# The attention-times-values matmuls on TensorE are issued in two parts per group, one after each half of the group's score work

A Trainium2 kernel in raw Bass, reviewed for correctness before it was run.

## The reference

~~~python
import numpy as np
import jax
import jax.numpy as jnp
def _softmax(x, axis=-1):
    return jax.nn.softmax(x, axis=axis)
def _gelu(x):
    return jax.nn.gelu(x, approximate=True)
def _silu(x):
    return jax.nn.silu(x)
def _sigmoid(x):
    return jax.nn.sigmoid(x)
def _layernorm(x, axis=-1, eps=1e-05):
    m = jnp.mean(x, axis=axis, keepdims=True)
    v = jnp.var(x, axis=axis, keepdims=True)
    return (x - m) / jnp.sqrt(v + eps)
def _scatter_add(tgt, idx, src, axis=0):
    return tgt.at[idx].add(src)
def _segment_sum(src, seg, n):
    return jax.ops.segment_sum(src, seg, n)
kernel_name = 'mk_seq_postln_d1_jaxref_r8_549e9b'
def setup_inputs(seed: int=0):
    np.random.seed(seed)
    _w = jnp.asarray
    def _L0_attn_setup():
        import jax, jax.numpy as jnp
        import numpy as np
        HEAD_NUM = 16
        NEG_BIG = 1000000.0
        key = jax.random.key(seed)
        ks = jax.random.split(key, 5)
        E = 128
        B, S = (1, 512)
        x = jax.random.normal(ks[0], (B, S, E), dtype=jnp.float32)
        W1 = jax.random.normal(ks[1], (E, 3 * E), dtype=jnp.float32) * (1.0 / np.sqrt(E))
        b1 = jax.random.normal(ks[2], (3 * E,), dtype=jnp.float32) * 0.02
        Wp = jax.random.normal(ks[3], (E, E), dtype=jnp.float32) * (1.0 / np.sqrt(E))
        bp = jax.random.normal(ks[4], (E,), dtype=jnp.float32) * 0.02
        return {'x': x, 'W1': W1, 'b1': b1, 'Wp': Wp, 'bp': bp}
    _L0_attn_in = _L0_attn_setup()
    def _L0_ffn_setup():
        import jax, jax.numpy as jnp
        import numpy as np
        DIM = 128
        def _reference_tuple_inner(x, W_r, W_k, W_v, mu_r, mu_k):
            B, T, C = x.shape
            x_prev = jnp.concatenate([jnp.zeros((B, 1, C), x.dtype), x[:, :-1, :]], axis=1)
            xr = mu_r * x + (1.0 - mu_r) * x_prev
            xk = mu_k * x + (1.0 - mu_k) * x_prev
            r = jax.nn.sigmoid(jnp.einsum('btc,dc->btd', xr, W_r))
            k = jnp.einsum('btc,dc->btd', xk, W_k)
            k_act = jnp.square(jax.nn.relu(k))
            out = r * jnp.einsum('btc,dc->btd', k_act, W_v)
            new_state = x[:, -1, :]
            return (out, new_state)
        key = jax.random.key(seed)
        ks = jax.random.split(key, 6)
        B, T, C = (8, 256, DIM)
        x = jax.random.normal(ks[0], (B, T, C), dtype=jnp.float32)
        s = 1.0 / np.sqrt(C)
        W_r = jax.random.uniform(ks[1], (C, C), jnp.float32, -s, s)
        W_k = jax.random.uniform(ks[2], (C, C), jnp.float32, -s, s)
        W_v = jax.random.uniform(ks[3], (C, C), jnp.float32, -s, s)
        mu_r = jax.random.uniform(ks[4], (C,), jnp.float32)
        mu_k = jax.random.uniform(ks[5], (C,), jnp.float32)
        return {'x': x, 'W_r': W_r, 'W_k': W_k, 'W_v': W_v, 'mu_r': mu_r, 'mu_k': mu_k}
    _L0_ffn_in = _L0_ffn_setup()
    _d = {'L0_attn_x': _L0_attn_in['x'], 'L0_attn_W1': _L0_attn_in['W1'], 'L0_attn_b1': _L0_attn_in['b1'], 'L0_attn_Wp': _L0_attn_in['Wp'], 'L0_attn_bp': _L0_attn_in['bp'], 'L0_ffn_W_r': _L0_ffn_in['W_r'], 'L0_ffn_W_k': _L0_ffn_in['W_k'], 'L0_ffn_W_v': _L0_ffn_in['W_v'], 'L0_ffn_mu_r': _L0_ffn_in['mu_r'], 'L0_ffn_mu_k': _L0_ffn_in['mu_k']}
    _x0 = _d['L0_attn_x']
    _d['L0_attn_x'] = jax.random.normal(jax.random.fold_in(jax.random.key(seed), 1), (16, 512, 128), dtype=_x0.dtype)
    del _x0
    return _d
def reference(L0_attn_x, L0_attn_W1, L0_attn_b1, L0_attn_Wp, L0_attn_bp, L0_ffn_W_r, L0_ffn_W_k, L0_ffn_W_v, L0_ffn_mu_r, L0_ffn_mu_k):
    def _L0_attn_ref(x, W1, b1, Wp, bp):
        import jax, jax.numpy as jnp
        import numpy as np
        HEAD_NUM = 16
        NEG_BIG = 1000000.0
        B, S, E = x.shape
        H = HEAD_NUM
        d = E // H
        dk = jnp.asarray(d, x.dtype) ** 0.5
        h = x @ W1 + b1
        h = jnp.swapaxes(h.reshape(B, S, H, 3 * d), 1, 2)
        q, k, v = (h[..., :d], h[..., d:2 * d], h[..., 2 * d:])
        w = jnp.einsum('bhqd,bhkd->bhqk', q, k) / dk
        mask = jnp.tril(jnp.ones((S, S), dtype=x.dtype))
        w = jax.nn.softmax(w * mask - (1.0 - mask) * NEG_BIG, axis=-1)
        a = jnp.einsum('bhqk,bhkd->bhqd', w, v)
        a = jnp.swapaxes(a, 1, 2).reshape(B, S, E)
        return a @ Wp + bp
    def _L0_ffn_ref(x, W_r, W_k, W_v, mu_r, mu_k):
        import jax, jax.numpy as jnp
        import numpy as np
        DIM = 128
        def _reference_tuple_inner(x, W_r, W_k, W_v, mu_r, mu_k):
            B, T, C = x.shape
            x_prev = jnp.concatenate([jnp.zeros((B, 1, C), x.dtype), x[:, :-1, :]], axis=1)
            xr = mu_r * x + (1.0 - mu_r) * x_prev
            xk = mu_k * x + (1.0 - mu_k) * x_prev
            r = jax.nn.sigmoid(jnp.einsum('btc,dc->btd', xr, W_r))
            k = jnp.einsum('btc,dc->btd', xk, W_k)
            k_act = jnp.square(jax.nn.relu(k))
            out = r * jnp.einsum('btc,dc->btd', k_act, W_v)
            new_state = x[:, -1, :]
            return (out, new_state)
        return _reference_tuple_inner(x, W_r, W_k, W_v, mu_r, mu_k)[0]
    x = L0_attn_x
    x = _layernorm(x + _L0_attn_ref(x, L0_attn_W1, L0_attn_b1, L0_attn_Wp, L0_attn_bp), axis=-1)
    x = _layernorm(x + _L0_ffn_ref(x, L0_ffn_W_r, L0_ffn_W_k, L0_ffn_W_v, L0_ffn_mu_r, L0_ffn_mu_k), axis=-1)
    return x
_drawn_inputs = setup_inputs
def setup_inputs(seed=0):
    import zlib
    import numpy as np
    out = dict(_drawn_inputs(seed))
    spreads = {}
    factors = {'L0_attn_b1': 3.065, 'L0_attn_bp': 2.784, 'L0_ffn_W_r': 3.182, 'L0_ffn_mu_r': 6.298}
    for name, (base, spread) in spreads.items():
        noise = np.random.default_rng([zlib.crc32(name.encode()), seed]).standard_normal(out[name].shape)
        drawn = base * np.exp(spread * noise) if base else spread * noise
        out[name] = jnp.asarray(drawn.astype(out[name].dtype))
    for name, factor in factors.items():
        out[name] = (out[name] * factor).astype(out[name].dtype)
    return out
~~~

## The kernel before

This version passed the check below.

~~~python
from contextlib import ExitStack
import concourse.bass as bass
from concourse import mybir
F32 = mybir.dt.float32
BF16 = mybir.dt.bfloat16
ACT = mybir.ActivationFunctionType
ALU = mybir.AluOpType
AX_X = mybir.AxisListType.X
P = 128
BATCH, SEQ, E = 16, 512, 128
HEADS, DH = 16, 8
PAIRS = HEADS // 2
BLK = 128
HROWS = 64
QBLK = 64
NQBLK = SEQ // QBLK
TT = SEQ // P
CHUNKS = 5
GROUPS = 2 * CHUNKS
BANKS = 3
QUARTET = 4
TERMS = 6 * DH
MROWS = 2
LEADING = 3 * DH
MAXIMA = QUARTET * NQBLK
PARTS = 3
LOADED = 16 * 2 * 2 * 4
EPS = 1e-5
MASKED = -1e30
SCALE = DH ** -0.5
C_IDENT, C_DUP, C_MASK, C_END = 0, 128, 256, 320
OFFSET = {"X": 3, "A": 2, "S": 1, "T": 0, "D": -1, "E": -2}
FIRST_STEP, LAST_STEP = -3, 17
SPARE_USES = {
    ("X", "xT"): (6, 1),
    ("A", "q"): (0, 1), ("A", "k"): (1, 1),
    ("S", "v"): (5, 1), ("S", "max0"): (6, 0),
    ("T", "max1"): (1, 0), ("T", "sums0"): (8, 1),
    ("D", "sums1"): (2, 1), ("D", "attnT"): (3, 1), ("D", "project"): (5, 0), ("D", "hT"): (8, 0),
    ("E", "key"): (2, 0), ("E", "gate"): (3, 0), ("E", "value"): (4, 1),
}
LATE = ("T", "D", "E")
LEAD = 0
def bank(n):
    return n % BANKS
def bank_free(n):
    return n - BANKS + 1
def active(stage, b):
    return 0 <= b + OFFSET[stage] < BATCH
def before(stage, b):
    return min(max(b + OFFSET[stage], 0), BATCH)
def late(b, g):
    t = GROUPS * b + g + LEAD
    return t // GROUPS, t % GROUPS
def spare_bank(use, n):
    return 0
def spare_order():
    order = {}
    for b in range(FIRST_STEP, LAST_STEP + 1):
        for g in range(GROUPS):
            for place in range(2):
                due = [(stage, use, frame) for (stage, use), at in SPARE_USES.items()
                       for frame, fg in [late(b, g) if stage in LATE else (b, g)]
                       if at == (fg, place) and active(stage, frame)]
                assert len(due) <= 1, due
                order[b, g, place] = [(stage, use, before(stage, frame)) for stage, use, frame in due]
    return order
ORDER = spare_order()
def shifted(b, g, by):
    at = GROUPS * b + g + by
    return at // GROUPS, at % GROUPS, 0
def spare_counts():
    counts, used = {}, {}
    for uses in ORDER.values():
        for _, use, n in uses:
            k = spare_bank(use, n)
            counts[use, n] = used.get(k, 0)
            used[k] = counts[use, n] + 1
    return counts
COUNTS = spare_counts()
def exp_chunk(c, i):
    if c == CHUNKS - 1:
        return [(i - i % 2 + j, i % 2, 2, SEQ // 2 * j, SEQ // 2) for j in range(2)]
    head = (c // 2 + i) % 2
    if c % 2 == 0:
        return [(i, head, 0, 0, SEQ)]
    return [(i, head, 1, 0, SEQ - BLK), (i, head, 3, SEQ - BLK, BLK)]
def max_chunk(c):
    wide = SEQ - QBLK * c
    if c in (0, CHUNKS - 1):
        return [(NQBLK - 1 - c, 0, wide)]
    return [(NQBLK - 1 - c, 0, wide), (c - 1, wide, SEQ - wide)]
def half_of(i, hh):
    return hh ^ (i % 2)
def block_program(nc, x, W1, b1, Wp, bp, Wr, Wk, Wv, mu_r, mu_k, consts, out):
    with ExitStack() as ctx:
        def sb(name, shape, dt=F32):
            return ctx.enter_context(nc.sbuf_tensor(name, shape, dt))
        def ps(name, shape):
            return ctx.enter_context(nc.psum_tensor(name, shape, F32))
        def sem(name):
            return ctx.enter_context(nc.semaphore(name))
        cst = sb("cst", [P, C_END])
        ident = cst[:, C_IDENT:C_IDENT + P]
        dup = sb("dup", [P, P], BF16)
        qmask = sb("qmask", [P, 2, QBLK], BF16)
        w1 = sb("w1", [E, 3 * E])
        w1p = sb("w1p", [E, 3, E])
        wff = sb("wff", [E, 3, E])
        wffT = sb("wffT", [E, 3, E])
        wp = sb("wp", [E, E])
        rows = sb("rows", [1, 4 * E])
        rowsp = sb("rowsp", [1, 3, E])
        ones = sb("ones", [1, P])
        bias = sb("bias", [P, 2 * E])
        vcol = sb("vcol", [E, 1])
        mus = sb("mus", [P, 2])
        half_power = sb("half_power", [P, TT])
        xa = sb("xa", [P, TT, E])
        xT = sb("xT", [P, 2, SEQ])
        qk_rest = sb("qk_rest", [P, 2, SEQ])
        qk_parts = sb("qk_parts", [P, 2 * PARTS, SEQ], BF16)
        qop = sb("qop", [P, 2, PAIRS, SEQ], BF16)
        kop = sb("kop", [P, 2, PAIRS, SEQ], BF16)
        vop = sb("vop", [P, 2, TT, PAIRS, 2, 4 * DH])
        rowmax = sb("rowmax", [P, 2, PAIRS, NQBLK])
        negmax = sb("negmax", [MAXIMA, P])
        negmax_parts = sb("negmax_parts", [MAXIMA, MROWS, P], BF16)
        probs = sb("probs", [P, 2, QUARTET, SEQ])
        osum = sb("osum", [P, 2, SEQ])
        inv = sb("inv", [P, 2, TT, QUARTET, 2])
        attn = sb("attn", [P, TT, HEADS, DH])
        attnT = sb("attnT", [E, SEQ])
        xres = sb("xres", [P, TT, E])
        xbias = sb("xbias", [P, TT, E])
        y = sb("y", [P, TT, E])
        stats = sb("stats", [P, 2, TT, 6])
        moments = sb("moments", [P, 2, TT, 2])
        vareps = sb("vareps", [P, 2, TT])
        rstd = sb("rstd", [P, 2, TT])
        h = sb("h", [P, 2, TT, E])
        hT = sb("hT", [P, SEQ + 1])
        step_d = sb("step_d", [P, SEQ])
        scaled = sb("scaled", [P, 2, SEQ])
        mixed = sb("mixed", [P, 2, SEQ])
        krelu = sb("krelu", [P, SEQ])
        ksq = sb("ksq", [P, SEQ])
        gate = sb("gate", [P, SEQ])
        gated = sb("gated", [P, SEQ])
        z = sb("z", [P, TT, E])
        result = sb("result", [P, TT, E])
        tps = ps("tps", [P, BANKS, SEQ])
        sps = ps("sps", [P, BANKS, SEQ])
        ops = ps("ops", [P, SEQ])
        spare = ps("spare", [P, SEQ])
        d_parts = nc.dram_tensor("d_parts", (2, 2, 2, PAIRS, DH, PARTS, SEQ), BF16, kind="Internal").ap()
        d_max = nc.dram_tensor("d_max", (2, MROWS, 2, MAXIMA, QBLK), BF16, kind="Internal").ap()
        weights_in = sem("weights_in")
        kop_cleared = sem("kop_cleared")
        vop_cleared = sem("vop_cleared")
        setup_pe = sem("setup_pe")
        setup_act = sem("setup_act")
        setup_dve = sem("setup_dve")
        armed = sem("armed")
        xa_in = sem("xa_in")
        xres_in = sem("xres_in")
        spare_written = [sem("spare_written")]
        spare_read = [sem("spare_read")]
        qk_split = sem("qk_split")
        qk_high = sem("qk_high")
        qk_middle = sem("qk_middle")
        parts_out = sem("parts_out")
        ops_in = [sem("ops_in0"), sem("ops_in1")]
        s_done = sem("s_done")
        s_reduced = sem("s_reduced")
        max_high = sem("max_high")
        max_split = sem("max_split")
        max_out = sem("max_out")
        max_in = [sem("max_in0"), sem("max_in1")]
        t_done = sem("t_done")
        exp_done = sem("exp_done")
        masked = sem("masked")
        pv_done = sem("pv_done")
        o_copied = sem("o_copied")
        inv_done = sem("inv_done")
        xbias_done = sem("xbias_done")
        stats_done = sem("stats_done")
        moments_done = sem("moments_done")
        vareps_done = sem("vareps_done")
        rstd_done = sem("rstd_done")
        h_done = sem("h_done")
        step_done = sem("step_done")
        scaled_done = sem("scaled_done")
        mixed_done = sem("mixed_done")
        ksq_done = sem("ksq_done")
        z_done = sem("z_done")
        stats2_done = sem("stats2_done")
        moments2_done = sem("moments2_done")
        vareps2_done = sem("vareps2_done")
        rstd2_done = sem("rstd2_done")
        result_done = sem("result_done")
        stored = sem("stored")
        def wait(eng, semaphore, value):
            if value > 0:
                eng.wait_ge(semaphore, value)
        def is_written(eng, use, n, taken=None):
            if 0 <= n < BATCH and spare_bank(use, n) != taken:
                eng.wait_ge(spare_written[spare_bank(use, n)], COUNTS[use, n] + 1)
        def is_read(eng, use, n, taken=None):
            if 0 <= n < BATCH and spare_bank(use, n) != taken:
                eng.wait_ge(spare_read[spare_bank(use, n)], COUNTS[use, n] + 1)
        def part(i, t):
            return qk_parts[:, t if i == 0 else 2 * PARTS - 1 - t, :]
        spares = [spare]
        def run_steps(step):
            for b in range(FIRST_STEP, LAST_STEP + 1):
                step(b)
        block = ctx.enter_context(nc.Block())
        @block.sync
        def _(sp):
            for dst, src in (
                (cst[:], consts),
                (w1[:], W1),
                (wp[:], Wp),
                (wff[:, 0, :], Wr), (wff[:, 1, :], Wk), (wff[:, 2, :], Wv),
                (rows[:, 0:3 * E], b1.rearrange("(o n) -> o n", o=1)),
                (rows[:, 3 * E:], bp.rearrange("(o n) -> o n", o=1)),
                (mus[:, 0:1], mu_r.rearrange("(n o) -> n o", o=1)),
                (mus[:, 1:2], mu_k.rearrange("(n o) -> n o", o=1)),
            ):
                sp.dma_start(dst, src).then_inc(weights_in, 16)
            def load_operands(par, half):
                prs = slice(QUARTET * half, QUARTET * half + QUARTET)
                for hh in range(2):
                    r = HROWS * hh
                    for qk_i, operand, order in ((0, qop, (0, 0, 1)), (1, kop, (2, 1, 2))):
                        src = d_parts[par, qk_i, hh, prs]
                        for i, part in enumerate(order):
                            sp.dma_start(operand[r + DH * i:r + DH * i + DH, par, prs, :],
                                         src[:, :, part, :].rearrange("p d n -> d p n")).then_inc(ops_in[half], 16)
                        sp.dma_start(operand[r + LEADING:r + TERMS, par, prs, :],
                                     src.rearrange("p d t n -> (d t) p n")).then_inc(ops_in[half], 16)
            def load_max(par, half, count):
                wait(sp, max_split, count + 1)
                sp.dma_start(d_max[half].rearrange("i h r q -> r i h q"),
                             negmax_parts[:].rearrange("r i (h q) -> r i h q", h=2)).then_inc(max_out, 16)
                wait(sp, max_out, 16 * (count + 1))
                for hh in range(2):
                    r = HROWS * hh + TERMS
                    for odd in range(2):
                        sp.dma_start(qop[r:r + MROWS, par, QUARTET * half + odd:QUARTET * half + QUARTET:2, :],
                                     d_max[half, :, half_of(odd, hh)].rearrange(
                                         "i (p o a) q -> o i p (a q)", o=2, a=NQBLK)[odd])\
                            .then_inc(max_in[half], 16)
            def step(b):
                par, other = b % 2, 1 - b % 2
                if active("S", b):
                    wait(sp, parts_out, 16 * before("A", b))
                    wait(sp, t_done, 4 * GROUPS * before("T", b))
                    wait(sp, s_done, 4 * GROUPS * before("S", b))
                    load_operands(other, 1)
                if active("T", b):
                    load_max(par, 1, 2 * before("T", b) + 1)
                if active("X", b):
                    is_written(sp, "xT", before("X", b) - 1)
                    sp.dma_start(xa[:], x[b + OFFSET["X"]].rearrange("(t p) e -> p t e", p=P)).then_inc(xa_in, 16)
                if active("D", b):
                    wait(sp, xbias_done, before("D", b))
                    sp.dma_start(xres[:], x[b + OFFSET["D"]].rearrange("(t p) e -> p t e", p=P)).then_inc(xres_in, 16)
                if active("A", b):
                    wait(sp, qk_split, 2 * (before("A", b) + 1))
                    wait(sp, ops_in[0], LOADED * before("A", b))
                    wait(sp, ops_in[1], LOADED * before("S", b))
                    sp.dma_start(d_parts[par].rearrange("k h p d t n -> (h p d) k t n"),
                                 qk_parts[:].rearrange("r (k t) n -> r k t n", k=2)).then_inc(parts_out, 16)
                if active("A", b):
                    wait(sp, parts_out, 16 * (before("A", b) + 1))
                    if before("A", b) == 0:
                        sp.wait_ge(kop_cleared, 1)
                    if active("T", b):
                        wait(sp, t_done, 4 * GROUPS * before("T", b) + 4 * CHUNKS)
                    if active("S", b):
                        wait(sp, s_done, 4 * GROUPS * before("S", b) + 2 * GROUPS)
                    load_operands(par, 0)
                if active("S", b):
                    load_max(other, 0, 2 * before("S", b))
                if active("E", b):
                    wait(sp, result_done, before("E", b) + 1)
                    sp.dma_start(out[b + OFFSET["E"]].rearrange("(t p) e -> p t e", p=P), result[:]).then_inc(stored, 16)
            run_steps(step)
            sp.wait_ge(stored, 16 * BATCH)
        @block.tensor
        def _(pe):
            pe.wait_ge(weights_in, 16 * 10)
            for i in range(3):
                last = nc.tensor.transpose(spare[:, E * i:E * i + E], wff[:, i, :], ident)
            last.then_inc(setup_pe, 1)
            pe.wait_ge(setup_act, 1)
            pe.wait_ge(setup_dve, 1)
            for i in range(3):
                last = nc.tensor.matmul(spare[:, i:i + 1], rowsp[:, i, :], ones[:, 0:1], start=True, stop=True)
            last.then_inc(setup_pe, 1)
            pe.wait_ge(setup_act, 2)
            nc.tensor.matmul(spare[:, E:2 * E], ones[:], rows[:, 3 * E:], start=True, stop=False)
            nc.tensor.matmul(spare[:, E:2 * E], vcol[:].to_broadcast([E, P]), wp[:], start=False, stop=True)\
                .then_inc(setup_pe, 1)
            pe.wait_ge(armed, 1)
            def rowmax_transpose(spare, par, half):
                src = rowmax[:, par, QUARTET * half:QUARTET * half + QUARTET, :].rearrange("p a b -> p (a b)")
                return nc.tensor.transpose(spare[0:MAXIMA, 0:P], src, ident)
            def tokens_by_weights(spare, tokensT, weights):
                for t in range(TT):
                    last = nc.tensor.matmul(spare[:, P * t:P * t + P], tokensT[:, P * t:P * t + P], weights,
                                            start=True, stop=True)
                return last
            def spare_use(use, n):
                k, par = spare_bank(use, n), n % 2
                spare = spares[k]
                wait(pe, spare_read[k], COUNTS[use, n])
                if use == "xT":
                    wait(pe, xa_in, 16 * (n + 1))
                    for t in range(TT):
                        last = nc.tensor.transpose(spare[:, P * t:P * t + P], xa[:, t, :], ident)
                elif use in ("q", "k"):
                    is_read(pe, "xT", n, k)
                    last = nc.tensor.matmul(spare[:], w1p[:, "qk".index(use), :], xT[:, par], start=True, stop=True)
                elif use == "v":
                    is_read(pe, "xT", n, k)
                    last = tokens_by_weights(spare, xT[:, par], w1p[:, 2, :])
                elif use == "max0":
                    wait(pe, s_reduced, 4 * GROUPS * n + 2 * GROUPS)
                    last = rowmax_transpose(spare, par, 0)
                elif use == "max1":
                    wait(pe, s_reduced, 4 * GROUPS * (n + 1))
                    last = rowmax_transpose(spare, par, 1)
                elif use in ("sums0", "sums1"):
                    half = int(use[-1])
                    wait(pe, o_copied, 2 * n + half + 1)
                    for t in range(TT):
                        last = nc.tensor.transpose(spare[:, P * t:P * t + P], osum[:, half, P * t:P * t + P], ident)
                elif use == "attnT":
                    is_read(pe, "sums0", n, k)
                    is_read(pe, "sums1", n, k)
                    for t in range(TT):
                        last = nc.tensor.transpose(spare[:, P * t:P * t + P],
                                                   attn[:, t].rearrange("q h d -> q (h d)"), ident)
                elif use == "project":
                    is_read(pe, "attnT", n, k)
                    last = tokens_by_weights(spare, attnT, wp[:])
                elif use == "hT":
                    wait(pe, h_done, n + 1)
                    for t in range(TT):
                        last = nc.tensor.transpose(spare[:, P * t:P * t + P], h[:, par, t, :], ident)
                elif use == "key":
                    wait(pe, mixed_done, 2 * n + 2)
                    last = nc.tensor.matmul(spare[:], wffT[:, 1, :], mixed[:, 1, :], start=True, stop=True)
                elif use == "gate":
                    last = tokens_by_weights(spare, mixed[:, 0, :], wffT[:, 0, :])
                elif use == "value":
                    wait(pe, ksq_done, n + 1)
                    last = tokens_by_weights(spare, ksq, wffT[:, 2, :])
                last.then_inc(spare_written[k], 1)
            def t_chunks(batch, g, i):
                n, par = 4 * GROUPS * batch + 4 * g + i, batch % 2
                half, c = divmod(g, CHUNKS)
                if c == 0 and i == 0:
                    wait(pe, max_in[half], 64 * (batch + 1))
                wait(pe, exp_done, bank_free(n + 1))
                chunks = [exp_chunk(c, i), exp_chunk(c, i + 1)]
                for j in range(len(chunks[0])):
                    for k in range(2):
                        t, hh, a, off, w = chunks[k][j]
                        pair = QUARTET * half + t
                        r = slice(HROWS * hh, HROWS * hh + TERMS + MROWS)
                        last = nc.tensor.matmul(tps[:, bank(n + k), off:off + w],
                                                kop[r, par, pair, BLK * a:BLK * a + BLK],
                                                qop[r, par, pair, BLK * a:SEQ], start=True, stop=True)
                        if j == len(chunks[0]) - 1:
                            last.then_inc(t_done, 1)
            def s_masks(batch, g, i):
                n = 4 * GROUPS * batch + 4 * g + i
                half, c = divmod(g, CHUNKS)
                wait(pe, s_reduced, bank_free(n + 1))
                blocks = max_chunk(c)
                for k in range(2):
                    r = slice(HROWS * k, HROWS * k + QBLK)
                    dst = sps[:, bank(n + k), :]
                    if len(blocks) == 1:
                        dst, src = dst[:, blocks[0][2] - QBLK:blocks[0][2]], qmask[r, 0, :]
                    else:
                        apart = blocks[1][2]
                        dst = dst[:, SEQ - 2 * apart:].rearrange("p (j s) -> p j s", j=2)[:, :, apart - QBLK:]
                        src = qmask[r]
                    nc.tensor.matmul(dst, dup[r, :], src, start=True, stop=False, skip_group_check=True)
            def s_chunks(batch, g, i):
                n, par = 4 * GROUPS * batch + 4 * g + i, batch % 2
                half, c = divmod(g, CHUNKS)
                if c == 0 and i == 0:
                    wait(pe, ops_in[half], LOADED * (batch + 1))
                blocks = max_chunk(c)
                for j, (a, off, w) in enumerate(blocks):
                    for k in range(2):
                        pair = QUARTET * half + i + k
                        for hh in range(2):
                            r = slice(HROWS * hh, HROWS * hh + TERMS)
                            out = HROWS * half_of(i + k, hh)
                            last = nc.tensor.matmul(sps[out:out + QBLK, bank(n + k), off:off + w],
                                                    qop[r, par, pair, QBLK * a:QBLK * a + QBLK],
                                                    kop[r, par, pair, 0:w], start=False,
                                                    stop=j == len(blocks) - 1, skip_group_check=True)
                        if j == len(blocks) - 1:
                            last.then_inc(s_done, 1)
            def pv(batch, g):
                par = batch % 2
                half, c = divmod(g, CHUNKS)
                if c == 0:
                    wait(pe, o_copied, 2 * batch + half)
                    if half == 0:
                        is_read(pe, "v", batch)
                wait(pe, masked, GROUPS * batch + g + 1)
                by_pair = sorted((t, hh, j, i) for i in range(QUARTET)
                                 for j, (t, hh, _, _, _) in enumerate(exp_chunk(c, i)))
                per_pair = len(by_pair) // QUARTET
                for k in range(per_pair):
                    for t in range(QUARTET):
                        _, hh, j, i = by_pair[per_pair * t + k]
                        _, _, a, off, w = exp_chunk(c, i)[j]
                        last = nc.tensor.matmul(ops[32 * t:32 * t + 32, BLK * a:SEQ],
                                                vop[:, par, a, QUARTET * half + t, hh, :],
                                                probs[:, g % 2, i, off:off + w],
                                                start=c == 0, stop=c == CHUNKS - 1, skip_group_check=True)
                last.then_inc(pv_done, 1)
            def step(b):
                for g in range(GROUPS):
                    tb, tg = late(b, g)
                    for i in range(0, QUARTET, 2):
                        if active("T", tb):
                            t_chunks(before("T", tb), tg, i)
                        if active("S", b):
                            s_masks(before("S", b), g, i)
                            s_chunks(before("S", b), g, i)
                        for _, use, n in ORDER[b, g, i // 2]:
                            spare_use(use, n)
                    if tg == 0 and active("D", tb):
                        pv(before("D", tb), GROUPS - 1)
                    elif tg > 0 and active("T", tb):
                        pv(before("T", tb), tg - 1)
            run_steps(step)
        @block.scalar
        def _(act):
            act.wait_ge(setup_pe, 1)
            nc.scalar.copy(wffT[:, 0:2].rearrange("p a b -> p (a b)"), spare[:, 0:2 * E])
            nc.scalar.activation(wffT[:, 2, :], spare[:, 2 * E:3 * E], ACT.Copy, scale=0.5).then_inc(setup_act, 1)
            act.wait_ge(setup_pe, 2)
            nc.scalar.copy(bias[:, 0:2], spare[:, 0:2])
            nc.scalar.copy(vcol[:], spare[:, 2:3]).then_inc(setup_act, 1)
            act.wait_ge(setup_pe, 3)
            nc.scalar.copy(bias[:, E:2 * E], spare[:, E:2 * E]).then_inc(setup_act, 1)
            act.wait_ge(setup_act, 3)
            act.wait_ge(armed, 1)
            def spare_use(use, n):
                if use in ("sums0", "sums1", "project", "value"):
                    return
                k, par = spare_bank(use, n), n % 2
                spare = spares[k]
                if use in ("max0", "max1"):
                    wait(act, max_split, 2 * n + int(use[-1]))
                is_written(act, use, n)
                if use == "xT":
                    ins = nc.scalar.copy(xT[:, par], spare[:])
                elif use == "v":
                    if n == 0:
                        act.wait_ge(vop_cleared, 2)
                    wait(act, pv_done, GROUPS * (n - 1))
                    for hh in range(2):
                        ins = nc.scalar.copy(vop[:, par, :, :, hh, DH * hh:DH * hh + DH],
                                             spare[:].rearrange("k (t p h d) -> k h t p d", t=TT, p=PAIRS, h=2)[:, hh])
                elif use == "attnT":
                    ins = nc.scalar.copy(attnT[:], spare[:])
                elif use in ("q", "k"):
                    i = "qk".index(use)
                    wait(act, parts_out, 16 * n)
                    nc.scalar.activation(part(i, 0), spare[:], ACT.Identity, bias=bias[:, i:i + 1])\
                        .then_inc(qk_high, 1)
                    return
                elif use in ("max0", "max1"):
                    ins = nc.scalar.activation(negmax[:], spare[0:MAXIMA, 0:P], ACT.Copy, scale=-1.0)
                elif use == "hT":
                    wait(act, mixed_done, 2 * n)
                    ins = nc.scalar.copy(hT[:, 1:SEQ + 1], spare[:])
                elif use == "key":
                    wait(act, ksq_done, n)
                    ins = nc.scalar.activation(krelu[:], spare[:], ACT.Relu)
                elif use == "gate":
                    is_read(act, "value", n - 1, k)
                    ins = nc.scalar.activation(gate[:], spare[:], ACT.Tanh, scale=0.5)
                ins.then_inc(spare_read[k], 1)
            def exp_chunk_of(batch, g, i):
                half, c = divmod(g, CHUNKS)
                if i == 0:
                    wait(act, pv_done, GROUPS * batch + g - 1)
                n = 4 * GROUPS * batch + 4 * g + i
                wait(act, t_done, n + 1)
                nc.scalar.activation(probs[:, g % 2, i, :], tps[:, bank(n), :], ACT.Exp, scale=SCALE)\
                    .then_inc(exp_done, 1)
            def copy_o(n, half):
                is_written(act, ("sums0", "sums1")[half], n - 1)
                wait(act, pv_done, GROUPS * n + CHUNKS * (half + 1))
                nc.scalar.copy(osum[:, half, :], ops[:]).then_inc(o_copied, 1)
            def split_middle(n, i):
                is_read(act, "qk"[i], n)
                nc.scalar.copy(part(i, 1), qk_rest[:, i, :]).then_inc(qk_middle, 1)
            def scale_steps(n):
                wait(act, step_done, n + 1)
                wait(act, mixed_done, 2 * n)
                for i in range(2):
                    nc.scalar.activation(scaled[:, i, :], step_d[:], ACT.Copy, scale=mus[:, i:i + 1])\
                        .then_inc(scaled_done, 1)
            def step(b):
                for g in range(GROUPS):
                    tb, tg = late(b, g)
                    for place in range(2):
                        if active("T", tb):
                            exp_chunk_of(before("T", tb), tg, 2 * place)
                            exp_chunk_of(before("T", tb), tg, 2 * place + 1)
                        for _, use, n in ORDER[b, g, place]:
                            spare_use(use, n)
                        if place == 0 and tg == 1 and active("D", tb):
                            copy_o(before("D", tb), 1)
                        if place == 0 and tg == CHUNKS + 1 and active("T", tb):
                            copy_o(before("T", tb), 0)
                    if g in (1, 2) and active("A", b):
                        split_middle(before("A", b), g - 1)
                    if tg == 9 and active("D", tb):
                        scale_steps(before("D", tb))
            run_steps(step)
        @block.vector
        def _(dve):
            nc.vector.memset(ones[:], 1.0)
            nc.vector.memset(hT[:, 0:1], 0.0)
            dve.wait_ge(weights_in, 16 * 10)
            nc.vector.tensor_copy(dup[:], cst[:, C_DUP:C_DUP + P])
            for j in range(2):
                nc.vector.tensor_copy(qmask[:, j, :], cst[:, C_MASK:C_MASK + QBLK])
            for i in range(3):
                order = "c (h p d) -> c h p d" if i < 2 else "c (p h d) -> c h p d"
                nc.vector.tensor_copy(
                    w1p[:, i, :].rearrange(order, h=2, d=DH),
                    w1[:].rearrange("c (p h i d) -> c i h p d", h=2, i=3, d=DH)[:, i])
                last = nc.vector.tensor_copy(
                    rowsp[:, i, :].rearrange(order, h=2, d=DH),
                    rows[:, 0:3 * E].rearrange("c (p h i d) -> c i h p d", h=2, i=3, d=DH)[:, i])
            last.then_inc(setup_dve, 1)
            dve.wait_ge(setup_dve, 1)
            dve.wait_ge(setup_act, 3)
            nc.vector.memset(half_power[:], -0.5).then_inc(armed, 1)
            def reduce_chunk(batch, g, i):
                n, par = 4 * GROUPS * batch + 4 * g + i, batch % 2
                half, c = divmod(g, CHUNKS)
                wait(dve, s_done, n + 1)
                for a, off, w in max_chunk(c):
                    last = nc.vector.reduce_max(rowmax[:, par, QUARTET * half + i, a:a + 1],
                                                sps[:, bank(n), off:off + w], axis=AX_X)
                last.then_inc(s_reduced, 1)
            def layer_norm_moments(src, i, n, done_stats, done_moments):
                for t in range(TT):
                    last = nc.vector.bn_stats(out=stats[:, i, t, :], in_=src[:, t, :])
                last.then_inc(done_stats, 1)
                wait(dve, done_stats, n + 1)
                for t in range(TT):
                    last = nc.vector.bn_aggr(out=moments[:, i, t, :], in_=stats[:, i, t, :])
                last.then_inc(done_moments, 1)
            def spare_use(use, n):
                if use not in ("q", "k", "sums0", "sums1", "project", "value"):
                    return
                k = spare_bank(use, n)
                spare = spares[k]
                if use in ("q", "k"):
                    i = "qk".index(use)
                    wait(dve, qk_high, 2 * n + i + 1)
                    wait(dve, qk_split, 2 * (n - 1) + i + 1)
                    last = nc.vector.scalar_tensor_tensor(qk_rest[:, i, :], spare[:], bias[:, i:i + 1], part(i, 0),
                                                          ALU.add, ALU.subtract)
                elif use in ("sums0", "sums1"):
                    half = int(use[-1])
                    is_written(dve, use, n)
                    is_written(dve, "attnT", n - 1, k)
                    tiles = spare[:].rearrange("q (t r s h d) -> q s t r h d", t=TT, r=QUARTET, s=2, h=2)
                    nc.vector.reciprocal(inv[:, half], tiles[:, 1, :, :, :, 0]).then_inc(inv_done, 1)
                    wait(dve, inv_done, 2 * n + half + 1)
                    for t in range(TT):
                        last = nc.vector.tensor_tensor(
                            attn[:, t, DH * half:DH * half + DH].rearrange("q (r h) d -> q r h d", h=2),
                            tiles[:, 0, t], inv[:, half, t].unsqueeze(3).to_broadcast([P, QUARTET, 2, DH]), ALU.mult)
                elif use == "project":
                    wait(dve, xbias_done, n + 1)
                    is_written(dve, use, n)
                    last = nc.vector.tensor_tensor(y[:].rearrange("p t e -> p (t e)"), spare[:],
                                                   xbias[:].rearrange("p t e -> p (t e)"), ALU.add)
                elif use == "value":
                    wait(dve, z_done, n)
                    is_read(dve, "gate", n, k)
                    is_written(dve, use, n)
                    last = nc.vector.scalar_tensor_tensor(gated[:], gate[:], 1.0, spare[:], ALU.add, ALU.mult)
                last.then_inc(spare_read[k], 1)
            def normalise(i, n, src, dst, done_rstd, done):
                wait(dve, done_rstd, n + 1)
                for t in range(TT):
                    last = nc.vector.tensor_scalar(dst[:, t, :], src[:, t, :], moments[:, i, t, 0:1],
                                                   rstd[:, i, t:t + 1], ALU.subtract, ALU.mult)
                last.then_inc(done, 1)
            def step(b):
                for g in range(GROUPS):
                    tb, tg = late(b, g)
                    if active("S", b):
                        reduce_chunk(before("S", b), g, 0)
                        reduce_chunk(before("S", b), g, 1)
                    for _, use, n in ORDER[b, g, 0]:
                        spare_use(use, n)
                    if tg == 7 and active("D", tb):
                        n = before("D", tb)
                        wait(dve, z_done, n - 1)
                        normalise(0, n, y, h[:, n % 2], rstd_done, h_done)
                    if tg == 9 and active("E", tb):
                        n = before("E", tb)
                        wait(dve, stored, 16 * n)
                        normalise(1, n, z, result, rstd2_done, result_done)
                    if tg == 5 and active("D", tb):
                        n = before("D", tb)
                        is_read(dve, "project", n)
                        layer_norm_moments(y, 0, n, stats_done, moments_done)
                    if tg == 6 and active("E", tb):
                        n = before("E", tb)
                        wait(dve, z_done, n + 1)
                        layer_norm_moments(z, 1, n, stats2_done, moments2_done)
                    if active("S", b):
                        reduce_chunk(before("S", b), g, 2)
                        reduce_chunk(before("S", b), g, 3)
                    for _, use, n in ORDER[b, g, 1]:
                        spare_use(use, n)
            run_steps(step)
        @block.gpsimd
        def _(pool):
            nc.gpsimd.memset(vop[:], 0.0).then_inc(vop_cleared, 1)
            nc.gpsimd.memset(kop[:], 1.0).then_inc(kop_cleared, 1)
            pool.wait_ge(vop_cleared, 1)
            for hh in range(2):
                last = nc.gpsimd.memset(vop[:].rearrange("k b t p h c -> k (b t p) h c")[
                    :, :, hh, (2 + hh) * DH:(3 + hh) * DH], 1.0)
            last.then_inc(vop_cleared, 1)
            pool.wait_ge(armed, 1)
            def mask_group(batch, g):
                wait(pool, exp_done, 4 * GROUPS * batch + 4 * g + 4)
                for _, _, _, off, _ in exp_chunk(g % CHUNKS, 0):
                    v = probs[:, g % 2, :, off:off + BLK]
                    last = nc.gpsimd.affine_select(out=v, in_=v, compare_op=ALU.is_ge, fill=0.0, base=0,
                                                   pattern=[[0, QUARTET], [1, BLK]], channel_multiplier=-1)
                last.then_inc(masked, 1)
            def split_low(n, i):
                wait(pool, qk_middle, 2 * n + i + 1)
                nc.gpsimd.tensor_tensor(part(i, 2), qk_rest[:, i, :], part(i, 1), ALU.subtract).then_inc(qk_split, 1)
            def split_max(n, half):
                m = 2 * n + half
                is_read(pool, ("max0", "max1")[half], n)
                wait(pool, max_out, 16 * m)
                nc.gpsimd.tensor_scalar(negmax_parts[:, 0, :], negmax[:], 1.0, 0.0, ALU.mult, ALU.add).then_inc(max_high, 1)
                wait(pool, max_high, m + 1)
                nc.gpsimd.tensor_tensor(negmax_parts[:, 1, :], negmax[:], negmax_parts[:, 0, :], ALU.subtract)\
                    .then_inc(max_split, 1)
            def inverse_deviation(i, n, done_moments, done_eps, done_rstd):
                wait(pool, done_moments, n + 1)
                nc.gpsimd.tensor_scalar(vareps[:, i, :], moments[:, i, :, 1], EPS, None, ALU.add).then_inc(done_eps, 1)
                wait(pool, done_eps, n + 1)
                nc.gpsimd.tensor_tensor(rstd[:, i, :], vareps[:, i, :], half_power[:], ALU.pow).then_inc(done_rstd, 1)
            def mix_step(n):
                is_read(pool, "hT", n)
                nc.gpsimd.tensor_tensor(step_d[:], hT[:, 1:SEQ + 1], hT[:, 0:SEQ], ALU.subtract)\
                    .then_inc(step_done, 1)
            def mix_sum(n):
                for i in range(2):
                    wait(pool, scaled_done, 2 * n + i + 1)
                    nc.gpsimd.tensor_tensor(mixed[:, i, :], scaled[:, i, :], hT[:, 0:SEQ], ALU.add)\
                        .then_inc(mixed_done, 1)
            def step(b):
                for g in range(GROUPS):
                    tb, tg = late(b, g)
                    if tg == 0 and active("E", tb):
                        mix_sum(before("E", tb))
                    if tg == 3 and active("E", tb):
                        n = before("E", tb)
                        is_read(pool, "key", n)
                        nc.gpsimd.tensor_tensor(ksq[:], krelu[:], krelu[:], ALU.mult).then_inc(ksq_done, 1)
                    for half, use in enumerate(("max0", "max1")):
                        for _, due, n in ORDER.get(shifted(b, g, -1), []):
                            if due == use:
                                split_max(n, half)
                    if g in (2, 3) and active("A", b):
                        split_low(before("A", b), g - 2)
                    if tg == 3 and active("D", tb):
                        n = before("D", tb)
                        wait(pool, xres_in, 16 * (n + 1))
                        is_read(pool, "project", n - 1)
                        nc.gpsimd.tensor_tensor(xbias[:], xres[:],
                                                bias[:, E:2 * E].unsqueeze(1).to_broadcast([P, TT, E]),
                                                ALU.add).then_inc(xbias_done, 1)
                    if tg == 5 and active("E", tb):
                        n = before("E", tb)
                        is_read(pool, "value", n)
                        wait(pool, result_done, n)
                        nc.gpsimd.tensor_tensor(z[:].rearrange("p t e -> p (t e)"), gated[:],
                                                h[:, n % 2].rearrange("p t e -> p (t e)"), ALU.add).then_inc(z_done, 1)
                    if tg == 6 and active("D", tb):
                        inverse_deviation(0, before("D", tb), moments_done, vareps_done, rstd_done)
                    if tg == 7 and active("E", tb):
                        inverse_deviation(1, before("E", tb), moments2_done, vareps2_done, rstd2_done)
                    if tg == 9 and active("D", tb):
                        mix_step(before("D", tb))
                    if active("T", tb):
                        mask_group(before("T", tb), tg)
            run_steps(step)
def shape_constants(np):
    c = np.zeros((P, C_END), np.float32)
    c[:, C_IDENT:C_IDENT + P] = np.eye(P)
    c[:, C_DUP:C_DUP + P] = np.tile(np.eye(QBLK), (2, 2))
    c[:, C_MASK:C_MASK + QBLK] = np.tile(np.triu(np.full((QBLK, QBLK), MASKED), 1), (2, 1))
    return c
INPUTS = ["L0_attn_x", "L0_attn_W1", "L0_attn_b1", "L0_attn_Wp", "L0_attn_bp",
          "L0_ffn_W_r", "L0_ffn_W_k", "L0_ffn_W_v", "L0_ffn_mu_r", "L0_ffn_mu_k"]
def kernel(**inputs):
    import numpy as np
    import concourse.bacc as bacc
    from concourse.bass_utils import run_bass_kernel_spmd
    nc = bacc.Bacc("TRN2", target_bir_lowering=False, num_devices=1)
    arrays = {name: np.ascontiguousarray(inputs[name]) for name in INPUTS}
    arrays["shape_constants"] = shape_constants(np)
    args = [nc.dram_tensor(name, a.shape, mybir.dt.from_np(a.dtype), kind="ExternalInput").ap()
            for name, a in arrays.items()]
    args.append(nc.dram_tensor("out", (BATCH, SEQ, E), F32, kind="ExternalOutput").ap())
    block_program(nc, *args)
    return run_bass_kernel_spmd(nc, [arrays], core_ids=[0]).results[0]["out"]
~~~

## The change

Each group's probabilities-by-values product used to be issued in one run after all of the next group's score and mask matmuls. It is now cut into two parts, issued after the `i = 0` and `i = 2` halves, so that TensorE's work is spread more evenly between ScalarE's exponentials and VectorE's row maxima. Chunks with one block per pair are split by columns, 256 and 256. Chunks with two blocks per pair put one block in each part. The group's completion is signalled only by the second part.

~~~diff
--- before.py
+++ after.py
@@ -409,28 +409,34 @@
                                                     kop[r, par, pair, 0:w], start=False,
                                                     stop=j == len(blocks) - 1, skip_group_check=True)
                         if j == len(blocks) - 1:
                             last.then_inc(s_done, 1)
-            def pv(batch, g):
+            def pv(batch, g, part):
                 par = batch % 2
                 half, c = divmod(g, CHUNKS)
-                if c == 0:
+                if c == 0 and part == 0:
                     wait(pe, o_copied, 2 * batch + half)
                     if half == 0:
                         is_read(pe, "v", batch)
                 wait(pe, masked, GROUPS * batch + g + 1)
                 by_pair = sorted((t, hh, j, i) for i in range(QUARTET)
                                  for j, (t, hh, _, _, _) in enumerate(exp_chunk(c, i)))
                 per_pair = len(by_pair) // QUARTET
-                for k in range(per_pair):
+                for k in range(per_pair) if per_pair == 1 else range(part, part + 1):
                     for t in range(QUARTET):
                         _, hh, j, i = by_pair[per_pair * t + k]
                         _, _, a, off, w = exp_chunk(c, i)[j]
-                        last = nc.tensor.matmul(ops[32 * t:32 * t + 32, BLK * a:SEQ],
+                        first = BLK * a
+                        if per_pair == 1:
+                            w = w // 2
+                            off, first = off + w * part, first + w * part
+                        last = nc.tensor.matmul(ops[32 * t:32 * t + 32, first:first + w],
                                                 vop[:, par, a, QUARTET * half + t, hh, :],
                                                 probs[:, g % 2, i, off:off + w],
-                                                start=c == 0, stop=c == CHUNKS - 1, skip_group_check=True)
-                last.then_inc(pv_done, 1)
+                                                start=c == 0 and part == 0, stop=c == CHUNKS - 1 and part == 1,
+                                                skip_group_check=True)
+                if part == 1:
+                    last.then_inc(pv_done, 1)
             def step(b):
                 for g in range(GROUPS):
                     tb, tg = late(b, g)
                     for i in range(0, QUARTET, 2):
@@ -440,12 +446,12 @@
                             s_masks(before("S", b), g, i)
                             s_chunks(before("S", b), g, i)
                         for _, use, n in ORDER[b, g, i // 2]:
                             spare_use(use, n)
-                    if tg == 0 and active("D", tb):
-                        pv(before("D", tb), GROUPS - 1)
-                    elif tg > 0 and active("T", tb):
-                        pv(before("T", tb), tg - 1)
+                        if tg == 0 and active("D", tb):
+                            pv(before("D", tb), GROUPS - 1, i // 2)
+                        elif tg > 0 and active("T", tb):
+                            pv(before("T", tb), tg - 1, i // 2)
             run_steps(step)
         @block.scalar
         def _(act):
             act.wait_ge(setup_pe, 1)
~~~

## The check

The check is the build for the chip, then a run in the instruction-level simulator with its race detector on. The run must end, and the outputs must be finite and agree with the reference within bounds. The ways it can end:

A. it passes
B. a data race: two accesses to the same memory (SBUF, PSUM or DRAM) that nothing orders, a PSUM bank conflict among them
C. a semaphore race: a wait that different increments can meet, or an increment or clear that is not ordered with a wait and can change what the wait sees
D. deadlock or hang: instructions wait on each other for ever, whether the build finds the cycle, the simulator stops, or the run times out
E. NaN or inf turns up in an output or on the way
F. wrong values: finite, but they differ from the reference by more than the check allows
G. a read of memory that was never written or still holds another tile's data, or an access out of bounds
H. the build refuses the kernel: no space, an operand or instruction that the hardware rules do not allow, or a check of the builder such as low-precision accumulation
I. the chip stops the program with an error

## The review, before the run

**Accumulation into `ops` (least trusted).** For `c == 0`, part 0 writes columns 0:256 of each 32-partition strip with `start=c == 0 and part == 0`. Part 1 writes columns 256:512 with start False.
- This is right only if part 0's start cleared the written-bits of the whole bank on that quadrant. The Trainium skill's PSUM page gives exactly that zero region: the full 2 KiB bank times the quadrants written. Part 1 therefore overwrites stale or never-written data.
- Starting part 1 as well would have cleared the bits of columns 0:256, and the next chunk would have lost the first half's sum.
- The passing version already relies on both halves of this rule. `s_masks` starts on a few columns and `s_chunks` then writes the rest with `start=False`. The four strips of `ops` also start separately without clearing one another.
- `ops` has its own bank (3 `tps`, 3 `sps`, `ops`, `spare` = 8), so starts issued between the parts do not touch its bits.

**Coverage of each chunk.**
- c = 0 and 2: `per_pair` is 1, a = 0, w = 512. The parts take off/first 0 and 256, so output and `probs` columns agree.
- c = 1 and 3: `per_pair` is 2. Part 0 takes a = 1, `ops` 128:512, w = 384. Part 1 takes a = 3, `ops` 384:512, w = 128, off 384.
- c = 4: `per_pair` is 2 with a = 2, `ops` 256:512, w = 256. Sorting by (t, hh, j, i) makes k the head, so each part handles one head for all four t.
- `first + w` equals `SEQ` in the chunks with two blocks per pair, and in part 1 of the chunks with one. The summation order per column is unchanged.
- Stop is set in part 1 of c = 4 for every strip. The group check is skipped, as before.

**Semaphore counts.** `pv_done` rises once per group, on part 1's last matmul. TensorE finishes matmuls in order, so it covers part 0. The waits `GROUPS * batch + g - 1` and `GROUPS * n + CHUNKS * (half + 1)` keep their meaning.

**Reuse of `probs`.** Group g+1 overwrites the slot of g-1 only after ScalarE sees pv of g-1 complete, which now means both parts. Both parts wait on `masked`.

**Reuse of `ops`.** Part 0 of c = 0 waits on `o_copied`, and part 1 follows it on the same queue. `copy_o` waits for the completed group, so ScalarE's read and TensorE's write of the bank stay ordered.

**`vop`.** The `is_read(pe, "v", batch)` wait stays in part 0, before any use. ScalarE's rewrite still waits `pv_done`.

**Deadlock, the other real risk.** TensorE now waits for `masked` of group tg-1 before it issues t/s chunks 2 and 3 of tg.
- `masked` of tg-1 needs the four exponentials of tg-1 and GpSimd's step tg-1. Their score matmuls were issued in the previous step.
- GpSimd's other waits in step tg-1 reach back only to work of that step or earlier. Examples: `split_max` at 2 and 7 needs `max1`/`max0` from (1,0) and (6,0); ksq at 3 needs key from (2,0); z at 5 needs value from (4,1); the deviation at 6 needs VectorE's step 5; `mix_step` at 9 needs hT from (8,0).
- xres is queued before SyncE's `qk_split` wait, so xbias at step 3 is reachable.
- `o_copied` at tg = 1 and 6: `copy_o` runs at place 0. It comes after exponentials 0 and 1, fed by the `i = 0` chunks, and after the place 0 spare use. TensorE issues all of these before `pv(..., 0)`. Had `copy_o` sat at place 1, this would hang.
- `copy_o` needs pv of groups 9 and 4, whose part 1 ended in the previous step.

**Edges.** At b = 0, tg = 0, no pv is issued. At b = 16, tg = 0, both parts of the last group run through the D branch. The parameter `part` shadows the helper `part(i, t)`, which pv does not call. The conditional iterable in the `for` parses.

Chances: A 0.92, B 0.01, C 0.01, D 0.02, E 0.01, F 0.02, G 0.00, H 0.01, I 0.00.

Forecast: A

## The result

The version passed the check. It also gave the right result on a Trainium2 chip.

## An earlier try

An earlier version of this change produced NaN or inf:

~~~text
NonfiniteError: inv has 4096 nonfinite elements, 50%
~~~

From that version to this one:

~~~diff
--- before.py
+++ after.py
@@ -432,7 +432,8 @@
                         last = nc.tensor.matmul(ops[32 * t:32 * t + 32, first:first + w],
                                                 vop[:, par, a, QUARTET * half + t, hh, :],
                                                 probs[:, g % 2, i, off:off + w],
-                                                start=c == 0, stop=c == CHUNKS - 1, skip_group_check=True)
+                                                start=c == 0 and part == 0, stop=c == CHUNKS - 1 and part == 1,
+                                                skip_group_check=True)
                 if part == 1:
                     last.then_inc(pv_done, 1)
             def step(b):
~~~

## Which parts matter

Each of these was run through the same check:

- the change without its part at lines 424 to 424 (from `for k in range(per_pair):`) of the kernel before: gave wrong values ("output 0 (16, 512, 128): relative error 2.621e-02 (under 2e-2 is asked for); farthest at (8, 195, 81): 0.04308191314339638 for -0.1763063669204712")
- the change without its part at lines 428 to 432 (from `last = nc.tensor.matmul(ops[32 * t:32 * t + 32, BLK * a:SEQ],`) of the kernel before: failed with a data race ("PsumBankConflict: PSUM bank conflict (core 0): Activation READ(ops) and the earlier PE WRITE(ops) both use PSUM bank 6, partitions 0-31, and nothing orders them: the earlier instruction is PE instruction #5611 and engine Activation is only synchronized with PE instructions through #5610. Two engines may not access one 2048-byte PSUM bank within the same 32-partition quadrant at the same time, reads included and whether or not their bytes overlap (here partitions 0-31 on PE and 0-127 on Activation): the bank is one single-ported RAM per partition and the ")

## Why

**One start per strip.** Each 32-partition strip of `ops` is one accumulation group that runs through all five chunks. `start=c == 0 and part == 0` opens it once. The Trainium skill's PSUM page says a start clears the written-bits, not the data, of the whole 2 KiB bank on the quadrants it writes. So part 0 writes columns 0:256, and part 1 finds clear bits at 256:512 and overwrites them. Later chunks then add.

**The earlier try decides this.** It had `start=c == 0` in both parts. Part 1's start cleared the bits of columns 0:256, which part 0 had just filled. Chunk 1 then overwrote columns 128:256, and chunk 2 overwrote 0:128.

Chunk 2 carries the other head of each pair, and `vop` holds zeros in the rows of the first head. By this trace the first head's sum becomes exactly zero for queries 0 to 127, and `nc.vector.reciprocal` gives inf.

The tool named `inv`, which fits. The trace gives 128 queries times four pairs, which is 512 per half, and the multiply reads each of them `DH` times through `to_broadcast([P, QUARTET, 2, DH])`; 4096 was reported. That number equals one whole half of `inv`; what was counted is not shown. The same hunk also changed `stop`, but the earlier try set `stop` on the same matmuls as the kernel before, both blocks of chunk 4, and that kernel passed; the page also says the last flag has no observable effect.

**Each product exactly once.** `for k in range(per_pair) if per_pair == 1 else range(part, part + 1)` gives each part one block of a two-block chunk. With the old loop, both parts issue both blocks. Key blocks 1, 2 and 3 then count twice in values and sums, against once for block 0.

The result stays finite, and the relative error was 2.621e-02 against 2e-2. Queries below 128 see only block 0 and stay right; the farthest element, query 195, lies above them.

**One completion per group.** `if part == 1:` keeps `pv_done` at one increment per group. Leaving out lines 428 to 432 removed this guard, the column split and the single start together. The reported conflict comes from the count. With two increments per group, the wait for 160 in `copy_o(15, 1)` is met after 80 groups, half-way through the run.

In earlier batches `copy_o` at `tg == 1` follows exponentials whose `t_done` matmuls come after the pv matmuls in TensorE's order, so a stale count is masked there. For batch 15 the score stage is over, and ScalarE's last tie to TensorE is the final `t_done`.

The numbers confirm it, counting only matmuls and transposes from 1. Setup has 8, and each batch has 64 + 40 + 128 + 41 + 80 = 353, in total 5656. After the last score matmul come 12 pv matmuls, 9 of stage E for batch 14, 16 of stage D and 9 of stage E for batch 15. So #5610 is the last score matmul. #5611 is the first matmul of group 8, part 1, in batch 15, at t = 0 and so on partitions 0-31, as reported.

**No cycle.** TensorE now meets `wait(pe, masked, GROUPS * batch + g + 1)` in the middle of a step. The masked group is the previous step's, whose score matmuls stand earlier in its queue. Part 0 of a half's first chunk waits on `o_copied`. `copy_o` sits at place 0, behind exponentials whose matmuls TensorE has already issued. A hang from `copy_o` at place 1 is not run.

## On a chip

The version gave the right result on a Trainium2 chip, so the simulator's whole-bank clearing by a start is not left open for these inputs; the skill's PSUM page reports the same rule as measured on silicon. What stays open is whether the split makes the kernel faster, since no timing is shown.

## The review in hindsight

The forecast was right. The deciding step was to ask what part 0's start does to columns it does not write, and to answer with the zero region: bank times quadrant. The review also wrote out the alternative, "Starting part 1 as well would have cleared the bits of columns 0:256, and the next chunk would have lost the first half's sum". That is the earlier try.

That sentence is slightly loose. Only columns 128:256 fall to the next chunk; 0:128 survive until chunk 2, where one head's sum becomes zero. Following it that far would have predicted inf in `inv` rather than merely a wrong sum.

The `pv_done` count was checked correctly against its waits. The review did not note that the last batch is where that count stands alone, with no later score matmuls to tie ScalarE to TensorE. That is where the run with two increments per group was caught.

## What to carry to other kernels

When an accumulating matmul is cut by columns, give the start flag only to the first piece issued in that bank and quadrant: a second start clears the bits of the piece before it, and the damage appears when a later matmul that should add to that piece overwrites it. When a loop body becomes two calls, count how often each product and each semaphore increment now happens. Check semaphore counts in the last trips too, where other waits that hid a stale count have run out. A product counted twice on both sides of a normalisation can stay finite and land just outside the tolerance.
